# A change to a kernel

A Trainium2 kernel in Tile. Each change is traced through the code before it is run; then its result is given, and at the end why.

## The inputs

The reference program's inputs, by name, type and shape:

~~~text
x: float32 [16, 128, 256]
ctx_2048: float32 [16, 128, 256]
mask_BxS2_bk0: bool [16, 128]
L0_xattn_wq: float32 [256, 256]
L0_xattn_bq: float32 [256]
L0_xattn_wkv: float32 [512, 256]
L0_xattn_bkv: float32 [512]
L0_xattn_wp: float32 [256, 256]
L0_xattn_bp: float32 [256]
L0_ffn_attn_norm_w: float32 [256]
L0_ffn_q_w: float32 [2048, 256]
L0_ffn_k_w: float32 [512, 256]
L0_ffn_v_w: float32 [512, 256]
L0_ffn_o_w: float32 [256, 2048]
L0_ffn_q_norm_w: float32 [128]
L0_ffn_k_norm_w: float32 [128]
L0_ffn_ffn_norm_w: float32 [256]
L0_ffn_gate_w: float32 [8, 256]
L0_ffn_wg: float32 [8, 176, 256]
L0_ffn_wu: float32 [8, 176, 256]
L0_ffn_wd: float32 [8, 256, 176]
L1_ffn_w_gate: float32 [1024, 256]
L1_ffn_w_up: float32 [1024, 256]
L1_ffn_w_down: float32 [256, 1024]
L1_ffn_subln_weight: float32 [1024]
L2_xattn_q_w: float32 [256, 256]
L2_xattn_q_b: float32 [256]
L2_xattn_k_w: float32 [256, 256]
L2_xattn_k_b: float32 [256]
L2_xattn_v_w: float32 [256, 256]
L2_xattn_v_b: float32 [256]
L2_xattn_k_img_w: float32 [256, 256]
L2_xattn_k_img_b: float32 [256]
L2_xattn_v_img_w: float32 [256, 256]
L2_xattn_v_img_b: float32 [256]
L2_xattn_o_w: float32 [256, 256]
L2_xattn_o_b: float32 [256]
L2_xattn_norm_q_w: float32 [256]
L2_xattn_norm_k_w: float32 [256]
L2_xattn_norm_k_img_w: float32 [256]
L2_ffn_A: float32 [64, 16, 256]
L2_ffn_B: float32 [64, 256, 16]
L2_ffn_W: float32 [256, 256]
L2_ffn_bias: float32 [256]
L3_xattn_Wq: float32 [256, 256]
L3_xattn_bq: float32 [256]
L3_xattn_Wkv: float32 [256, 512]
L3_xattn_bkv: float32 [512]
L3_xattn_Wp: float32 [256, 256]
L3_xattn_bp: float32 [256]
L3_ffn_gate_w: float32 [8, 256]
L3_ffn_expert_gate: float32 [8, 176, 256]
L3_ffn_expert_up: float32 [8, 176, 256]
L3_ffn_expert_down: float32 [8, 256, 176]
L3_ffn_shared_gate: float32 [352, 256]
L3_ffn_shared_up: float32 [352, 256]
L3_ffn_shared_down: float32 [256, 352]
~~~

## The kernel

This version passes the check below. Parts that the changes do not touch are left out, as marked.

~~~python
from contextlib import contextmanager
import numpy as np
import concourse.bacc as bacc
import concourse.bass as bass
import concourse.tile as tile
from concourse import mybir
from concourse.bass_utils import run_bass_kernel_spmd
from concourse.masks import make_identity
F32 = mybir.dt.float32
BF16 = mybir.dt.bfloat16
F16 = mybir.dt.float16
I16 = mybir.dt.int16
# ... lines 13 to 16 left out
AX = mybir.AxisListType
PSUM = bass.MemoryType.PSUM
P = 128
NT = 16
D = 256
NH = 16
T = NT * P
# ... lines 24 to 26 left out
class Net:
# ... lines 28 to 31 left out
        self.ps = self.tag = None
        self.setup()
    def setup(self):
# ... lines 35 to 40 left out
        self.mhalf = c.tile([P, NH], F32, name="mhalf")
# ... lines 42 to 53 left out
        self.causal = c.tile([P, P], F32, name="causal")
        nc.gpsimd.memset(self.causal, 0.0)
        nc.gpsimd.affine_select(self.causal, self.causal, pattern=[[-1, P]], compare_op=ALU.is_ge,
                                fill=NEG, base=0, channel_multiplier=1)
        self.x = [c.tile([P, D], F32, name=f"x{t}", tag=f"x{t}") for t in range(NT)]
        self.ctxT = c.tile([P, 2, T], F32, name="ctxT")
    def load_x(self):
        for t in range(NT):
# ... lines 62 to 72 left out
    def rows(self, name, tag, cols=None):
        a = self.i[name]
        if cols is not None:
            a = a[cols]
        n = a.shape[0]
        t = self.w.tile([P, n], F32, name=f"r_{name}", tag=tag)
        self.nc.sync.dma_start(t, a.partition_broadcast(P))
        return t
    def cols(self, name, tag):
        n = self.i[name].shape[0] // P
        t = self.w.tile([P, n], F32, name=f"c_{name}", tag=tag)
        self.nc.sync.dma_start(t, self.i[name].rearrange("(c p) -> p c", p=P))
        return t
    @contextmanager
    def stream(self, name, bufs=2, small=3):
# ... lines 88 to 93 stand in the diff
    def s(self, n=1, name="sm", dtype=F32):
        return self.small.tile([P, n], dtype, name=name, tag=f"{name}{n}")
    @contextmanager
    def psum(self, **bufs):
        with self.tc.tile_pool(name="psum", bufs=1, space=PSUM) as self.ps:
            self.bufs = bufs
            yield
            self.ps = None
    def bank(self, shape, tag, name, dtype=F32):
        return self.ps.tile(shape, dtype, name=name, tag=tag, bufs=self.bufs[tag])
    def mm(self, shape, name="mm", dtype=F32):
        return self.bank(shape, self.tag or "mm", name, dtype)
    def tp(self, shape, name="tp", dtype=F32):
        return self.bank(shape, self.tag or ("tp" if "tp" in self.bufs else "mm"), name, dtype)
    def sc(self, shape, name="sc", dtype=F32):
        return self.bank(shape, "sc", name, dtype)
    def rpow(self, out, in_, scale, eps):
# ... lines 111 to 113 left out
        nc.gpsimd.tensor_scalar(v, in_, scale, eps, ALU.mult, ALU.add)
# ... lines 115 to 117 left out
        st = self.small.tile([P, 6], F32, name="ln_st", tag="ln_st")
        nc.vector.bn_stats(st, self.x[t])
        mv = self.small.tile([P, 2], F32, name="ln_mv", tag="ln_mv")
# ... lines 121 to 123 left out
        h = pool.tile([P, D], F32, name="ln_h", tag="ln_h")
        nc.vector.tensor_scalar(h, self.x[t], mv[:, 0:1], r, ALU.subtract, ALU.mult)
        return h
    def sumsq(self, in_, pool, n=D, junk=None):
# ... lines 128 to 130 left out
        self.nc.scalar.activation(junk, in_, AF.Square, accum_out=ss)
        return ss
    def transposed(self, src, n, pool, name, scale=None, shift=None, dtype=F32, tag=None, bufs=None):
        nc = self.nc
        out = pool.tile([P, n, P], dtype, name=name, tag=tag or name, **({"bufs": bufs} if bufs else {}))
        for j0 in range(0, n, 4):
            m = min(4, n - j0)
            ps = self.tp([P, m, P])
            for j in range(m):
                nc.tensor.transpose(ps[:, j, :], src[:, (j0 + j) * P:(j0 + j + 1) * P], self.ident)
            if scale is not None:
                for j in range(m):
                    nc.vector.tensor_scalar(out[:, j0 + j, :], ps[:, j, :],
                                            scale[:, j0 + j:j0 + j + 1], None, ALU.mult)
            elif shift is not None:
                nc.vector.tensor_scalar(out[:, j0:j0 + m, :], ps, shift, None, ALU.add)
            elif (j0 // 4) % 2 == 0:
                nc.scalar.copy(out[:, j0:j0 + m, :], ps)
            else:
                nc.vector.tensor_copy(out[:, j0:j0 + m, :], ps)
        return out
    def matmul_acc(self, ps, pairs):
        n = len(pairs)
        for j, (a, b) in enumerate(pairs):
            self.nc.tensor.matmul(ps, a, b, start=(j == 0), stop=(j == n - 1))
    def quant(self, src, n, pool, name, floor=1e-8):
        nc = self.nc
        am = self.s(1, "am")
        nc.vector.tensor_reduce(am, src, AX.X, ALU.max, apply_absolute_value=True)
        sc = self.s(1, "qs")
        nc.vector.tensor_scalar(sc, am, 1.0 / 127.0, floor, ALU.mult, ALU.max)
        r = self.s(1, "qr")
        nc.vector.reciprocal(r, sc)
        v = pool.tile([P, n], F32, name="qv", tag=f"qv{n}")
        nc.vector.tensor_scalar(v, src, r, MAGIC, ALU.mult, ALU.add)
# ... lines 166 to 172 stand in the diff
            nc.gpsimd.tensor_tensor(kx, kT[oc].unsqueeze(1).to_broadcast([P, 4, P]),
                                    self.hmask[:, hs].unsqueeze(2).to_broadcast([P, 4, P]), ALU.mult)
            ps = self.mm([P, 4, P], "scores")
            nc.tensor.matmul(ps, qT[:, oc, :], kx, start=True, stop=True)
            mx = self.s(4, "mx")
            nc.vector.tensor_reduce(mx, ps, AX.X, ALU.max)
# ... lines 179 to 184 stand in the diff
        rz = self.s(NH, "rz")
        nc.vector.reciprocal(rz, av[:, :, 16])
        o = pool.tile([P, NH, 16], F32, name="o", tag="o")
        nc.vector.tensor_tensor(o, av[:, :, 0:16], rz.unsqueeze(2).to_broadcast([P, NH, 16]), ALU.mult)
        return o.rearrange("p h d -> p (h d)")
    def values(self, ps, bias, pool):
        v = pool.tile([P, NH, 17], F32, name="v", tag="v")
        self.nc.gpsimd.memset(v[:, :, 16:17], 1.0)
        self.nc.vector.tensor_tensor(v[:, :, 0:16], ps.rearrange("p (h d) -> p h d", d=16),
                                     bias.rearrange("p (h d) -> p h d", d=16), ALU.add)
        return v
    def quant_weight(self, name, pool, tag):
        nc = self.nc
        w = self.load(name, [P, 2, D], "x1", "(c p) i -> p c i", p=P)
        am = self.s(2, "wam")
        nc.vector.tensor_reduce(am, w, AX.X, ALU.max, apply_absolute_value=True)
        s = self.s(2, "ws")
        nc.vector.tensor_scalar(s, am, 1.0 / 127.0, 1e-8, ALU.mult, ALU.max)
        r = self.s(2, "wr")
        nc.vector.reciprocal(r, s)
        v = pool.tile([P, 2, D], F32, name="wv", tag="wv")
        wT = self.w.tile([P, 2, D], BF16, name=f"{name}T", tag=f"{tag}T")
        sb = self.w.tile([P, D], F32, name=f"{name}s", tag=f"{tag}s")
        bc = pool.tile([P, 2, P], F32, name="wbc", tag="wbc")
        ps = self.tp([P, 2, D], "wtp")
        pb = self.mm([P, D], "wsb")
        for oc in range(2):
            nc.vector.tensor_scalar(v[:, oc, :], w[:, oc, :], r[:, oc:oc + 1], MAGIC, ALU.mult, ALU.add)
            for ic in range(2):
                nc.tensor.transpose(ps[:, ic, oc * P:(oc + 1) * P], v[:, oc, ic * P:(ic + 1) * P], self.ident)
            nc.vector.tensor_scalar(bc[:, oc, :], self.ones, s[:, oc:oc + 1], None, ALU.mult)
            nc.tensor.matmul(pb[:, oc * P:(oc + 1) * P], bc[:, oc, :], self.ident, start=True, stop=True)
        nc.vector.tensor_scalar(wT, ps, -MAGIC, None, ALU.add)
        nc.vector.tensor_copy(sb, pb)
        return wT, sb
    def l0_xattn_weights(self):
        w = {}
        with self.tc.tile_pool(name="l0x_q", bufs=1) as pool:
            w["q"], w["sq"] = self.quant_weight("L0_xattn_wq", pool, "l0q")
            w["p"], w["sp"] = self.quant_weight("L0_xattn_wp", pool, "l0p")
        w["kv"] = self.load("L0_xattn_wkvT", [P, 2, 512], "x2", "(c p) o -> p c o", p=P)
        w["bq"], w["bp"] = self.rows("L0_xattn_bq", "b0"), self.rows("L0_xattn_bp", "b1")
        w["bv"] = self.rows("L0_xattn_bkv", "b2", slice(D, 2 * D))
        w["bk"] = self.cols("L0_xattn_bkv", "bc0")
        return w
    def l0_xattn(self, t, w, pool):
        nc = self.nc
        ctx = [self.ctxT[:, ic, t * P:(t + 1) * P] for ic in range(2)]
        ps = self.mm([P, 2, P], "kT")
        for oc in range(2):
            self.matmul_acc(ps[:, oc, :], [(w["kv"][:, ic, oc * P:(oc + 1) * P], ctx[ic]) for ic in range(2)])
        kT = pool.tile([P, 2, P], F32, name="kT", tag="kT")
        for oc in range(2):
            nc.scalar.activation(kT[:, oc, :], ps[:, oc, :], AF.Identity, bias=w["bk"][:, oc:oc + 1])
        ps = self.mm([P, D])
        self.matmul_acc(ps, [(ctx[ic], w["kv"][:, ic, D:]) for ic in range(2)])
# ... lines 241 to 253 stand in the diff
        y = pool.tile([P, D], F32, name="y", tag="q")
        nc.vector.scalar_tensor_tensor(y, ps, so, w["sp"], ALU.mult, ALU.mult)
        nc.gpsimd.tensor_tensor(self.x[t], self.x[t], w["bp"], ALU.add)
        nc.gpsimd.tensor_tensor(self.x[t], self.x[t], y, ALU.add)
    def moe_weights(self, layer, ne):
        n, tail = divmod(ne * 176, P)
        wgu = self.load(f"{layer}_wgu", [P, 2, ne, 352], "mgu", "(c p) (e n) -> p c e n", p=P, n=352)
        wd = self.w.tile([P, n + (tail > 0), D], F32, name=f"w_{layer}_wd", tag="md")
        src = self.i[f"{layer}_wd"]
        self.nc.sync.dma_start(wd[:, :n, :], src[:n * P].rearrange("(c p) d -> p c d", p=P))
        if tail:
            self.nc.sync.dma_start(wd[:tail, n, :], src[n * P:])
        gate = self.load(f"{layer}_gateT", [P, 2, 8], "gate", "(c p) e -> p c e", p=P)
        return gate, wgu, wd
    def moe(self, hT, weights, ne, eps, pool, abufs=2):
# ... lines 269 to 272 left out
        ps = self.mm([P, 8], "logits")
        self.matmul_acc(ps, [(hT[:, ic, :], gate[:, ic, :]) for ic in range(2)])
        nm = self.s(1, "nm")
        nc.vector.tensor_reduce(nm, ps, AX.X, ALU.max, negate=True)
        p, z = self.s(8, "gp"), self.s(1, "gz")
        nc.scalar.activation(p, ps, AF.Exp, bias=nm, accum_out=z)
        rz = self.s(1, "grz")
        nc.vector.reciprocal(rz, z)
        nc.vector.tensor_scalar(p, p, rz, None, ALU.mult)
# ... lines 282 to 285 left out
        fidx = self.s(2, "gfidx")
        nc.vector.tensor_copy(fidx, idx[:, :2])
        den, w = self.s(1, "gden"), self.s(2, "gw")
        nc.vector.tensor_scalar(den, top[:, 0:1], top[:, 1:2], eps, ALU.add, ALU.add)
        nc.vector.reciprocal(den, den)
        nc.vector.tensor_scalar(w, top[:, :2], den, 0.5, ALU.mult, ALU.mult)
        comb, one = pool.tile([P, ne], F32, name="comb", tag="comb"), self.s(8, "gone")
        nc.vector.tensor_scalar(comb[:, :8], self.iota[:, :8], fidx[:, 0:1], w[:, 0:1], ALU.is_equal, ALU.mult)
        nc.vector.tensor_scalar(one, self.iota[:, :8], fidx[:, 1:2], w[:, 1:2], ALU.is_equal, ALU.mult)
        nc.vector.tensor_tensor(comb[:, :8], comb[:, :8], one, ALU.add)
        if ne > 8:
            nc.gpsimd.memset(comb[:, 8:], 0.5)
        n, tail = divmod(width, P)
        act = pool.tile([P, (n + (tail > 0)) * P], F32, name="act", tag="act", bufs=abufs)
# ... lines 300 to 305 stand in the diff
            nc.scalar.activation(a, gu[:, :inner], AF.Tanh, scale=0.5)
# ... lines 307 to 312 stand in the diff
        if tail:
            pairs.append((aT[:tail, n, :], wd[:tail, n, :]))
        self.matmul_acc(out, pairs)
        return out
    def l0_ffn_weights(self, pool):
        nc, w = self.nc, {}
        w["q"] = self.load("L0_ffn_qT", [P, 2, 2048], "wa", "(c p) n -> p c n", p=P)
        w["kv"] = self.load("L0_ffn_kvT", [P, 2, 1024], "wc", "(c p) n -> p c n", p=P)
        w["o"] = self.load("L0_ffn_oT", [P, 16, D], "wb", "(c p) n -> p c n", p=P)
        w["an"], w["fn"] = self.cols("L0_ffn_attn_norm_w", "bc1"), self.cols("L0_ffn_ffn_norm_w", "bc2")
        qn, kn = self.rows("L0_ffn_q_norm_w", "b3"), self.rows("L0_ffn_k_norm_w", "b4")
        cs = self.load("rope", [P, 2, 64], "rope", pool=pool)
        ct, st = (pool.tile([P, 2, P], F32, name=n, tag=n) for n in ("ct", "st"))
        for j, n in enumerate((qn, kn)):
# ... lines 327 to 332 left out
        w["moe"] = self.moe_weights("L0_ffn", 8)
        return w
    def rotated(self, ps, w, j, pool):
        nc = self.nc
        x = ps.rearrange("p (h d) -> p h d", d=P)
        rot = pool.tile([P, 4, P], F32, name="rot", tag="rot")
        nc.scalar.activation(rot, x, AF.Square)
        s, n = self.s(4, "s4"), self.s(4, "n4")
        nc.vector.tensor_reduce(s, rot, AX.X, ALU.add)
        self.rpow(n, s, 1.0 / P, 1e-6)
        r = pool.tile([P, 4, P], F32, name="r", tag="r")
        rot = pool.tile([P, 4, P], F32, name="rot", tag="rot")
        ct, st = (w[c][:, j, :].unsqueeze(1).to_broadcast([P, 4, P]) for c in ("ct", "st"))
        nc.vector.tensor_tensor(r, x, ct, ALU.mult)
        nc.vector.tensor_tensor(rot[:, :, :64], x[:, :, 64:], st[:, :, :64], ALU.mult)
# ... lines 348 to 354 stand in the diff
        ss, n = self.sumsq(h, pool, junk=hn), self.s(1, "n")
# ... lines 356 to 427 stand in the diff
        with tc.tile_pool(name="l1x_w", bufs=1) as wp, tc.tile_pool(name="l1x", bufs=2) as pool:
            mask = wp.tile([P, NT, P], U8, name="mask", tag="mask")
            nc.sync.dma_start(mask, self.i["mask"].partition_broadcast(P))
            for t in range(NT):
                ctx = self.load("ctx", [P, D], "ctx", pool=pool, src=self.i["ctx"][t])
                m = pool.tile([P, P], F32, name="m", tag="m")
                nc.gpsimd.tensor_copy(m, mask[:, t, :])
                valid = self.s(1, "valid")
                nc.vector.tensor_reduce(valid, m, AX.X, ALU.max)
                neg = pool.tile([P, P], F32, name="neg", tag="neg")
                nc.gpsimd.tensor_scalar(neg, m, -1.0, -NEG, ALU.add, ALU.mult)
                h = self.layernorm(t, pool)
                hT = self.transposed(h, 2, pool, "hT")
                ps = self.mm([P, P], "scores")
                self.matmul_acc(ps, [(hT[:, c, :], self.ctxT[:, c, t * P:(t + 1) * P]) for c in range(2)])
# ... lines 443 to 445 left out
                nm, z, rz = self.s(1, "nm"), self.s(1, "z"), self.s(1, "rz")
                nc.vector.tensor_reduce(nm, s, AX.X, ALU.max, negate=True)
                nc.scalar.activation(s, s, AF.Exp, bias=nm, accum_out=z)
                nc.vector.reciprocal(rz, z)
                nc.vector.tensor_tensor(rz, rz, valid, ALU.mult)
                pT = self.transposed(s, 1, pool, "pT")
                ps = self.mm([P, D], "read")
                nc.tensor.matmul(ps, pT[:, 0, :], ctx, start=True, stop=True)
                nc.vector.scalar_tensor_tensor(self.x[t], ps, rz, self.x[t], ALU.mult, ALU.add)
    def l1_ffn(self):
        nc, tc = self.nc, self.tc
        W = 1024
        subln = self.rows("L1_ffn_subln_weight", "b4k")
        with tc.tile_pool(name="l1f", bufs=2) as pool:
# ... lines 460 to 463 left out
            for j, w in enumerate(raw):
                nc.vector.tensor_reduce(sums[:, j:j + 1], w, AX.XY, ALU.add, apply_absolute_value=True)
            ps = self.mm([P, 3], "wtot")
# ... lines 467 to 470 left out
            nc.vector.reciprocal(r, mean)
            tern = []
            for j, w in enumerate(raw):
# ... lines 474 to 478 left out
                tern.append(q)
            wg, wu, wd = tern
            for t in range(NT):
                h = self.layernorm(t, pool)
                sx, hT = self.quant(h, D, pool, "hT", 1e-5 / 127.0)
                gate, up = self.sc([P, W], "gate"), self.sc([P, W], "up")
                for ps, w in ((gate, wg), (up, wu)):
                    for n in range(0, W, 512):
                        self.matmul_acc(ps[:, n:n + 512], [(hT[:, c, :], w[:, c, n:n + 512]) for c in range(2)])
                cg, cu = self.s(1, "cg"), self.s(1, "cu")
                nc.vector.tensor_scalar(cg, sx, mean[:, 0:1], None, ALU.mult)
                nc.vector.tensor_scalar(cu, sx, mean[:, 1:2], None, ALU.mult)
                relu = pool.tile([P, W], F32, name="relu", tag="relu")
                nc.scalar.activation(relu, gate, AF.Relu, scale=cg)
# ... lines 493 to 495 left out
                ss, n = self.sumsq(a, pool, W), self.s(1, "n")
                self.rpow(n, ss, 1.0 / W, 1e-6)
                nc.vector.scalar_tensor_tensor(a, a, n, subln, ALU.mult, ALU.mult)
                sa, aT = self.quant(a, W, pool, "aT", 1e-5 / 127.0)
                ps = self.mm([P, D], "down")
                self.matmul_acc(ps, [(aT[:, c, :], wd[:, c, :]) for c in range(8)])
                cd = self.s(1, "cd")
                nc.vector.tensor_scalar(cd, sa, mean[:, 2:3], None, ALU.mult)
                nc.vector.scalar_tensor_tensor(self.x[t], ps, cd, self.x[t], ALU.mult, ALU.add)
    def l2_xattn(self):
        nc, tc = self.nc, self.tc
        qw = self.load("L2_xattn_qT", [P, 2, D], "x1", "(c p) n -> p c n", p=P)
        kvw = self.load("L2_xattn_kvT", [P, 2, 2 * D], "x2", "(c p) n -> p c n", p=P)
        ow = self.load("L2_xattn_oT", [P, 2, D], "x3", "(c p) n -> p c n", p=P)
# ... lines 510 to 516 stand in the diff
                k = pool.tile([P, D], F32, name="k", tag="k")
                nc.vector.tensor_tensor(k, ps[:, :D], kb, ALU.add)
                ss, n = self.sumsq(k, pool), self.s(1, "n")
                self.rpow(n, ss, 1.0 / D, 1e-6)
                nc.gpsimd.tensor_scalar(k, k, n, None, ALU.mult)
                kT = self.transposed(k, 2, pool, "kT", scale=kn)
                h = self.layernorm(t, pool)
                hT = self.transposed(h, 2, pool, "hT")
                ps = self.mm([P, D], "q")
                self.matmul_acc(ps, [(hT[:, c, :], qw[:, c, :]) for c in range(2)])
                q = pool.tile([P, D], F32, name="q", tag="q")
                nc.vector.tensor_tensor(q, ps, qb, ALU.add)
                ss, qs = self.sumsq(q, pool), self.s(1, "qs")
# ... lines 530 to 541 stand in the diff
        aw = self.load("L2_ffn_AT", [P, 2, A * R], "wc", "(c p) n -> p c n", p=P)
        bw = self.load("L2_ffn_B", [P, 8, D], "md", "(c p) n -> p c n", p=P)
        ww = self.load("L2_ffn_WT", [P, 2, D], "x1", "(c p) n -> p c n", p=P)
        bias = self.rows("L2_ffn_bias", "b0")
        with tc.tile_pool(name="l2f", bufs=2) as pool:
            for t in range(NT):
                h = self.layernorm(t, pool)
                hT = self.transposed(h, 2, pool, "hT")
                vecs = self.sc([P, A, R], "vecs")
                flat = vecs.rearrange("p a r -> p (a r)")
                for n in range(0, A * R, 512):
                    self.matmul_acc(flat[:, n:n + 512], [(hT[:, c, :], aw[:, c, n:n + 512]) for c in range(2)])
                sq = pool.tile([P, A, R], F32, name="sq", tag="sq")
                nc.scalar.activation(sq, vecs, AF.Square)
                ss = pool.tile([P, A], F32, name="ss", tag="ss")
                nc.vector.tensor_reduce(ss, sq, AX.X, ALU.add)
# ... lines 558 to 565 left out
                rb = routes.unsqueeze(2).to_broadcast([P, A, R])
# ... lines 567 to 569 left out
                nc.vector.tensor_reduce(v, z.rearrange("p a r -> p r a"), AX.X, ALU.add)
                nc.vector.tensor_scalar(v, v, 1.0 / (K * K), None, ALU.mult)
                z = pool.tile([P, A, R], F32, name="z", tag="z")
                nc.gpsimd.tensor_tensor(z, rb, v.unsqueeze(1).to_broadcast([P, A, R]), ALU.mult)
                zT = self.transposed(z.rearrange("p a r -> p (a r)"), 8, pool, "zT")
                ps = self.mm([P, D], "out")
                self.matmul_acc(ps, [(hT[:, c, :], ww[:, c, :]) for c in range(2)]
                                + [(zT[:, c, :], bw[:, c, :]) for c in range(8)])
                nc.gpsimd.tensor_tensor(self.x[t], self.x[t], bias, ALU.add)
                nc.vector.tensor_tensor(self.x[t], ps, self.x[t], ALU.add)
    def quant_heads(self, src, pool):
        nc = self.nc
        v = src.rearrange("p (h d) -> p h d", d=16)
        am, sc, r = self.s(NH, "ham"), self.s(NH, "hs"), self.s(NH, "hr")
        nc.vector.tensor_reduce(am, v, AX.X, ALU.max, apply_absolute_value=True)
        nc.vector.tensor_scalar(sc, am, 1.0 / 127.0, 1e-8, ALU.mult, ALU.max)
        nc.vector.reciprocal(r, sc)
        nc.gpsimd.tensor_tensor(v, v, r.unsqueeze(2).to_broadcast([P, NH, 16]), ALU.mult)
        nc.gpsimd.tensor_scalar(src, src, MAGIC, None, ALU.add)
        return v, sc
    def transposed_heads(self, src, out):
        ps = self.tp([P, 8, P], "htp", BF16)
        for j in range(8):
            self.nc.tensor.transpose(ps[:, j, :], src[:, 2 * j:2 * j + 2, :].rearrange("p h d -> p (h d)"), self.identb)
        self.nc.scalar.copy(out, ps)
    def l3_kv(self):
# ... lines 596 to 604 left out
        v = self.w.tile([P, NT, D], BF16, name="v_int", tag="wc")
        sv = self.w.tile([P, 2], F32, name="sv", tag="sv")
        with tc.tile_pool(name="l3k", bufs=2) as pool, tc.tile_pool(name="l3v", bufs=1) as vp:
            for t in range(NT):
                ps = self.mm([P, D], "k")
# ... lines 610 to 614 left out
                nc.vector.tensor_tensor(kh, kh, sk.unsqueeze(2).to_broadcast([P, NH, 16]), ALU.mult)
                parts = pool.tile([P, NH, 64], BF16, name="parts", tag="parts")
# ... lines 617 to 624 left out
            for oc in range(2):
                for n in range(0, T, 512):
                    ps = self.mm([P, 512], "vT")
                    self.matmul_acc(ps, [(kvw[:, c, D + oc * P:D + (oc + 1) * P], self.ctxT[:, c, n:n + 512])
                                         for c in range(2)])
                    nc.scalar.activation(vT[:, oc, n:n + 512], ps, AF.Identity, bias=vb[:, 2 + oc:3 + oc])
            am, r = self.s(2, "vam"), self.s(2, "vr")
            nc.vector.tensor_reduce(am, vT, AX.X, ALU.max, apply_absolute_value=True)
            nc.vector.tensor_scalar(sv, am, 1.0 / 127.0, 1e-8, ALU.mult, ALU.max)
            nc.vector.reciprocal(r, sv)
            vi = vp.tile([P, 2, T], BF16, name="vi", tag="vi")
            for oc in range(2):
                nc.vector.tensor_scalar(vT[:, oc, :], vT[:, oc, :], r[:, oc:oc + 1], MAGIC, ALU.mult, ALU.add)
                nc.gpsimd.tensor_scalar(vi[:, oc, :], vT[:, oc, :], -MAGIC, None, ALU.add)
            for t in range(0, NT, 4):
                ps = self.tp([P, 4, D], "vtp", BF16)
                for j in range(4):
                    for oc in range(2):
                        nc.tensor.transpose(ps[:, j, oc * P:(oc + 1) * P],
                                            vi[:, oc, (t + j) * P:(t + j + 1) * P], self.identb)
                nc.scalar.copy(v[:, t:t + 4, :], ps)
        return qw, ow, qb, ob, kst, v, sv
    def l3_xattn(self, qw, ow, qb, ob, kst, v, sv):
        nc, tc = self.nc, self.tc
        LAG = 4
        E = mybir.EngineType
        with (tc.tile_pool(name="l3x", bufs=2) as pool, tc.tile_pool(name="l3p", bufs=3) as pp,
              tc.tile_pool(name="l3t", bufs=LAG + 1) as tp):
            st = {}
            def norm(t):
                s = self.small.tile([P, 6], F32, name="ln_st", tag="ln_st")
                nc.vector.bn_stats(s, self.x[t])
                mv = self.small.tile([P, 2], F32, name="ln_mv", tag="ln_mv")
# ... lines 658 to 664 left out
            def turn_h(t):
                st["hT"] = self.transposed(st["h"], 2, pool, "hT")
            def project_q(t):
                st["q"] = self.mm([P, D], "q")
                self.matmul_acc(st["q"], [(st["hT"][:, c, :], qw[:, c, :]) for c in range(2)])
            def bias_q(t):
# ... lines 671 to 674 left out
                am, s4, r, sq = self.s(NH, "ham"), self.s(NH, "hs4"), self.s(NH, "hr"), self.s(NH, "hs")
                nc.vector.tensor_reduce(am, v, AX.X, ALU.max, apply_absolute_value=True)
                nc.vector.tensor_scalar(s4, am, 1.0 / 127.0, 4e-8, ALU.mult, ALU.max)
                nc.vector.reciprocal(r, s4)
                nc.vector.tensor_scalar(sq, s4, 0.25, None, ALU.mult)
                nc.gpsimd.tensor_tensor(v, v, r.unsqueeze(2).to_broadcast([P, NH, 16]), ALU.mult)
                nc.gpsimd.tensor_scalar(q, q, MAGIC, None, ALU.add)
                qi = pool.tile([P, NH, 64], BF16, name="qi", tag="qi")
# ... lines 683 to 686 left out
            def turn_q(t):
                st["qT", t] = pool.tile([P, 8, P], BF16, name="qT", tag="qT")
                self.transposed_heads(st["qi"], st["qT", t])
            def divide(t):
                rz, z = self.s(NH, "rz"), st.pop(("z", t))
                nc.vector.tensor_reduce(rz, z, AX.X, ALU.add)
                nc.vector.reciprocal(rz, rz)
                nc.vector.tensor_scalar(rz, rz, 2.0 ** 24, None, ALU.mult)
                st["o"] = pool.tile([P, NH, 16], F32, name="o", tag="o")
                nc.vector.tensor_tensor(st["o"], st.pop(("av", t)), rz.unsqueeze(2).to_broadcast([P, NH, 16]), ALU.mult)
                nc.gpsimd.tensor_tensor(self.x[t], self.x[t], ob, ALU.add)
            def turn_o(t):
                ps = st["oTp"] = self.mm([P, 2, P], "oTp")
# ... lines 700 to 702 left out
            def scale_o(t):
                st["oT"] = pool.tile([P, 2, P], F32, name="oT", tag="oT")
                for c in range(2):
                    nc.vector.tensor_scalar(st["oT"][:, c, :], st["oTp"][:, c, :], sv[:, c:c + 1], None, ALU.mult)
            def project_o(t):
                st["out"] = self.mm([P, D], "out")
                self.matmul_acc(st["out"], [(st["oT"][:, c, :], ow[:, c, :]) for c in range(2)])
            def residual(t):
                nc.vector.tensor_tensor(self.x[t], st["out"], self.x[t], ALU.add)
            def scores(u, q):
                t, hd = divmod(u, NH)
                j, rows = hd // 2, slice(64 * (hd % 2), 64 * (hd % 2) + 64)
                ps = st["s", u, q] = self.bank([P, 512], "piece", "piece")
                nc.tensor.matmul(ps, st["qT", t][rows, j, :], kst[q // 2][rows, j, 512 * (q % 2):512 * (q % 2) + 512],
                                 start=True, stop=True)
            def peak(u, q):
                if q == 0:
                    st["nm", u] = self.s(4, "nm")
                nc.vector.tensor_reduce(st["nm", u][:, q:q + 1], st["s", u, q], AX.X, ALU.max, negate=True)
            def exponentials(u):
                t, hd = divmod(u, NH)
                if hd == 0:
                    st["z", t] = pool.tile([P, NH, 4], F32, name="z", tag="z")
                nb, sq = self.s(1, "nb"), st["sq", t][:, hd:hd + 1]
                nc.vector.tensor_reduce(nb, st.pop(("nm", u)), AX.X, ALU.min)
                nc.vector.tensor_scalar(nb, nb, sq, LN255, ALU.mult, ALU.add)
                p = pp.tile([P, T], I16, name="p", tag="p")
                for q in range(4):
                    nc.scalar.activation(p[:, 512 * q:512 * q + 512], st.pop(("s", u, q)), AF.Exp, bias=nb, scale=sq,
                                         accum_out=st["z", t][:, hd, q:q + 1])
                pT = st["pT", u] = tp.tile([P, NT, P], I16, name="pT", tag="pT")
                nc.sync.dma_start_transpose(pT, p)
            def values(u):
                t, hd = divmod(u, NH)
                if hd == 0:
                    st["av", t] = self.bank([P, NH, 16], "av", "av")
                pb = st.pop(("pT", u)).bitcast(F16)
                for c in range(NT):
                    nc.tensor.matmul(st["av", t][:, hd, :], pb[:, c, :], v[:, c, hd * 16:(hd + 1) * 16],
                                     start=(c == 0), stop=(c == NT - 1))
            next_tile = {0: norm, 1: norm_apply, 2: turn_h, 3: project_q, 4: bias_q, 10: turn_q}
            last_tile = {LAG: divide, LAG + 1: turn_o, LAG + 2: scale_o, LAG + 3: project_o, LAG + 4: residual}
            N = NT * NH
            with tc.manual_schedule(engines={E.PE, E.DVE, E.Activation, E.Pool, E.SP}):
                for f in next_tile.values():
                    f(0)
                for q in range(2):
                    scores(0, q)
                peak(0, 0)
                peak(0, 1)
                for u in range(N + NH):
                    t, hd = divmod(u, NH)
                    if u < N:
                        for q in (2, 3):
                            scores(u, q)
                            peak(u, q)
                        exponentials(u)
                    if 0 <= u - LAG < N:
                        values(u - LAG)
                    if u + 1 < N:
                        for q in range(2):
                            scores(u + 1, q)
                    if t + 1 < NT and hd in next_tile:
                        next_tile[hd](t + 1)
                    if t > 0 and hd in last_tile:
                        last_tile[hd](t - 1)
                    if u + 1 < N:
                        for q in range(2):
                            peak(u + 1, q)
    def l3_ffn(self):
# ... lines 773 to 784 stand in the diff
        self.load_x()
        if "l0" in layers:
            with self.tc.tile_pool(name="w0", bufs=1) as self.w:
                self.l0()
        with self.tc.tile_pool(name="w1", bufs=1) as self.w:
            self.rest([n for n in layers if n != "l0"])
        if layers[-1] != "l3_ffn":
            for t in range(NT):
                self.nc.sync.dma_start(self.out[t], self.x[t])
    def rest(self, layers):
        for name in layers:
            if name == "l3_ffn":
                self.l3_ffn()
            elif name == "l3_xattn":
                with self.psum(mm=2, tp=2, sc=2):
                    kv = self.l3_kv()
# ... lines 801 to 807 stand in the diff
        tc.tile_pool(name="const", bufs=1) as const,
        tc.tile_pool(name="small", bufs=3) as small,
    ):
        Net(tc, (const, small), ins, out).run(layers)
def layouts(a):
    f = {k: np.asarray(v) for k, v in a.items()}
    d = {"x": f["x"], "ctxT": f["ctx_2048"].reshape(T, D).T}
    for n in ("wq", "wp", "bq", "bp", "bkv"):
        d[f"L0_xattn_{n}"] = f[f"L0_xattn_{n}"]
    d["L0_xattn_wkvT"] = f["L0_xattn_wkv"].T
    freqs = 1.0 / np.float32(1e6) ** (np.arange(0, P, 2, dtype=np.float32) / np.float32(P))
    angle = np.outer(np.arange(P, dtype=np.float32), freqs)
    d["rope"] = np.stack([np.cos(angle), np.sin(angle)], axis=1)
    for n in ("attn_norm_w", "ffn_norm_w", "q_norm_w", "k_norm_w"):
# ... lines 822 to 850 left out
def kernel(layers=Net.LAYERS, **inputs):
# ... lines 852 to 857 left out
    out = nc.dram_tensor("out", (NT, P, D), F32, kind="ExternalOutput").ap()
# ... lines 859 to 862 left out
~~~

## The check

Each version is built for the chip and then run in the instruction-level simulator with its race detector on. The run must end, and the outputs must be finite and agree with the reference within bounds. A version can fail by a data race, a semaphore race, a deadlock, NaN or inf, wrong values, a read of memory that it has not written, or a refusal by the build. The simulator fills memory that was never written with NaN and refuses most reads of bytes that still belong to an earlier tile. Tile gives a tile its slot at its first write; tiles of one tag take their slots in the order in which the code first writes them, while other ready work may be reordered; a deadlock over slots is found when the kernel is built. The race detector takes semaphore waits and drains, with what follows from them, as order. Queue order serves between TensorE's matmuls and transposes, except in the row-tile case below; on another engine it does not order a compute instruction's write after an earlier compute instruction's read, whatever the distance. It also counts as data races, when nothing orders them, two engines on one PSUM bank and 32-partition quadrant, reads included; two matmuls from different row tiles of one tiling mode into one bank and quadrant; and two Pool instructions in which different Q7 cores both read or both write the same 16 partitions, the cores being counted from each operand's start partition. A wait on an engine's compute instruction covers its earlier compute instructions. Most reads of SBUF or PSUM bytes last written under another tensor's name are refused, padding included.

## Change 1, to the kernel above

~~~diff
--- before.py
+++ after.py
@@ -88,6 +88,22 @@
         with (self.tc.tile_pool(name=name, bufs=bufs) as pool,
               self.tc.tile_pool(name=f"{name}_s", bufs=small) as sm):
             yield pool, sm, name
+    def side_by_side(self, starts):
+        running, step = [], 0
+        while running or any(k >= step for k in starts):
+            running += [(st, make(self.enter(st))) for st, make in starts.get(step, ())]
+            still = []
+            for st, gen in running:
+                self.enter(st)
+                try:
+                    next(gen)
+                    still.append((st, gen))
+                except StopIteration:
+                    pass
+            running, step = still, step + 1
+    def run_all(self, gen):
+        for _ in gen:
+            pass
     def enter(self, stream):
         pool, self.small, self.tag = stream
         return pool
@@ -166,7 +182,7 @@
         return sc, self.transposed(v, n // P, pool, name, shift=-MAGIC, dtype=BF16)
     def attention(self, qT, kT, v, scale, pool):
         nc = self.nc
-        av = self.mm([P, NH, 17], "av")
+        av = self.bank([P, NH, 17], "av", "av")
         for g in range(4):
             oc, hs = g // 2, slice(4 * (g % 2), 4 * (g % 2) + 4)
             kx = pool.tile([P, 4, P], F32, name="kx", tag="kx", bufs=2)
@@ -179,6 +195,7 @@
             p = pool.tile([P, 4, P], F32, name="p", tag="p", bufs=2)
             nc.vector.tensor_tensor(p, ps, mx.unsqueeze(2).to_broadcast([P, 4, P]), ALU.subtract)
             nc.scalar.activation(p, p, AF.Exp, scale=scale)
+            yield
             pT = self.transposed(p.rearrange("p h k -> p (h k)"), 4, pool, "pT", bufs=2)
             for h in range(4):
                 nc.tensor.matmul(av[:, 4 * g + h, :], pT[:, h, :], v[:, 4 * g + h, :], start=True, stop=True)
@@ -241,13 +258,15 @@
         v = self.values(ps, w["bv"], pool)
         h = self.layernorm(t, pool)
         sx, hT = self.quant(h, D, pool, "hT")
+        yield
         ps = self.mm([P, D])
         self.matmul_acc(ps, [(hT[:, ic, :], w["q"][:, ic, :]) for ic in range(2)])
         q = pool.tile([P, D], F32, name="q", tag="q")
         nc.vector.scalar_tensor_tensor(q, ps, sx, w["sq"], ALU.mult, ALU.mult)
         nc.gpsimd.tensor_tensor(q, q, w["bq"], ALU.add)
         qT = self.transposed(q, 2, pool, "qT")
-        o = self.attention(qT, [kT[:, oc, :] for oc in range(2)], v, 0.25, pool)
+        yield
+        o = yield from self.attention(qT, [kT[:, oc, :] for oc in range(2)], v, 0.25, pool)
         so, oT = self.quant(o, D, pool, "oT")
         ps = self.mm([P, D])
         self.matmul_acc(ps, [(oT[:, ic, :], w["p"][:, ic, :]) for ic in range(2)])
@@ -300,6 +319,8 @@
         if tail:
             nc.gpsimd.memset(act[:, width:], 0.0)
         for e in range(ne):
+            if e % 2 == 0:
+                yield
             gu = self.mm([P, 2 * inner], "gu")
             self.matmul_acc(gu, [(hT[:, ic, :], wgu[:, ic, e, :]) for ic in range(2)])
             a = pool.tile([P, inner], F32, name="ma", tag="ma")
@@ -307,6 +328,7 @@
             nc.vector.scalar_tensor_tensor(a, a, 1.0, gu[:, :inner], ALU.add, ALU.mult)
             nc.vector.scalar_tensor_tensor(act[:, e * inner:(e + 1) * inner], a, comb[:, e:e + 1], gu[:, inner:],
                                            ALU.mult, ALU.mult)
+        yield
         aT = self.transposed(act, n + (tail > 0), pool, "actT", bufs=abufs)
         out = self.mm([P, D], "moe")
         pairs = [(aT[:, c, :], wd[:, c, :]) for c in range(n)]
@@ -348,7 +370,7 @@
         nc.vector.tensor_tensor(rot[:, :, 64:], x[:, :, :64], st[:, :, 64:], ALU.mult)
         nc.gpsimd.tensor_tensor(r, r, rot, ALU.add)
         return r, n
-    def l0_attention(self, t, w, pool):
+    def l0_keys(self, t, w, tiles, pool):
         nc = self.nc
         h = self.layernorm(t, pool)
         hn = pool.tile([P, D], F32, name="hn", tag="hn")
@@ -356,72 +378,83 @@
         self.rpow(n, ss, 1.0 / D, 1e-6)
         nc.vector.tensor_scalar(hn, h, n, None, ALU.mult)
         hT = self.transposed(hn, 2, pool, "hT", scale=w["an"])
-        ps = self.mm([P, 512], "k")
+        yield
+        ps = self.bank([P, 512], "aq", "k")
         self.matmul_acc(ps, [(hT[:, c, :], w["kv"][:, c, :512]) for c in range(2)])
         r, n = self.rotated(ps, w, 1, pool)
         nc.gpsimd.tensor_tensor(r, r, n.unsqueeze(2).to_broadcast([P, 4, P]), ALU.mult)
-        kT = self.transposed(r.rearrange("p h d -> p (h d)"), 4, pool, "kT")
-        ps = self.mm([P, 512], "v")
+        ps = self.bank([P, 512], "aq", "v")
         self.matmul_acc(ps, [(hT[:, c, :], w["kv"][:, c, 512:]) for c in range(2)])
         v = pool.tile([P, 512], F32, name="v", tag="v")
         nc.scalar.copy(v, ps)
-        proj = self.mm([P, D], "oproj")
-        for g in range(4):
-            ps = self.mm([P, 512], "q")
-            self.matmul_acc(ps, [(hT[:, c, :], w["q"][:, c, g * 512:(g + 1) * 512]) for c in range(2)])
-            r, n = self.rotated(ps, w, 0, pool)
-            qT = self.transposed(r.rearrange("p h d -> p (h d)"), 4, pool, "qT")
-            qs, nb, z = self.s(4, "qs"), self.s(4, "nb"), self.s(4, "z")
-            nc.gpsimd.tensor_scalar(qs, n, P ** -0.5, None, ALU.mult)
-            ps = self.mm([P, 4, P], "scores")
-            for j in range(4):
-                nc.tensor.matmul(ps[:, j, :], qT[:, j, :], kT[:, g, :], start=True, stop=True)
-            s = pool.tile([P, 4, P], F32, name="s", tag="s")
-            nc.vector.tensor_tensor(s, ps, self.causal.unsqueeze(1).to_broadcast([P, 4, P]), ALU.add)
-            nc.vector.tensor_reduce(nb, s, AX.X, ALU.max, negate=True)
-            nc.vector.tensor_tensor(nb, nb, qs, ALU.mult)
-            for j in range(4):
-                nc.scalar.activation(s[:, j, :], s[:, j, :], AF.Exp, bias=nb[:, j:j + 1],
-                                     scale=qs[:, j:j + 1], accum_out=z[:, j:j + 1])
-            rz = self.s(4, "rz")
-            nc.vector.reciprocal(rz, z)
-            nc.gpsimd.tensor_tensor(s, s, rz.unsqueeze(2).to_broadcast([P, 4, P]), ALU.mult)
-            pT = self.transposed(s.rearrange("p h k -> p (h k)"), 4, pool, "pT")
-            ps = self.mm([P, 4, P], "oT")
-            nc.tensor.matmul(ps, v[:, g * P:(g + 1) * P], pT, start=True, stop=True)
-            oT = pool.tile([P, 4, P], F32, name="oT", tag="oT")
-            nc.scalar.copy(oT, ps)
-            for j in range(4):
-                c = 4 * g + j
-                nc.tensor.matmul(proj, oT[:, j, :], w["o"][:, c, :], start=(c == 0), stop=(c == 15))
-        hid = pool.tile([P, D], F32, name="hid", tag="hid")
-        nc.vector.tensor_tensor(hid, proj, h, ALU.add)
-        nc.gpsimd.tensor_tensor(self.x[t], self.x[t], hid, ALU.add)
-        return hid
-    def l0_moe(self, t, hid, w, pool):
-        nc = self.nc
+        yield
+        kT = self.transposed(r.rearrange("p h d -> p (h d)"), 4, pool, "kT")
+        tiles[t] = h, hT, kT, v
+    def l0_group(self, t, g, w, tiles, pool):
+        nc = self.nc
+        h, hT, kT, v = tiles[t]
+        ps = self.bank([P, 512], "aq", "q")
+        self.matmul_acc(ps, [(hT[:, c, :], w["q"][:, c, g * 512:(g + 1) * 512]) for c in range(2)])
+        r, n = self.rotated(ps, w, 0, pool)
+        qs, nb, z, rz = self.s(4, "qs"), self.s(4, "nb"), self.s(4, "z"), self.s(4, "rz")
+        nc.gpsimd.tensor_scalar(qs, n, P ** -0.5, None, ALU.mult)
+        qT = self.transposed(r.rearrange("p h d -> p (h d)"), 4, pool, "qT")
+        yield
+        ps = self.bank([P, 4, P], "as", "scores")
+        for j in range(4):
+            nc.tensor.matmul(ps[:, j, :], qT[:, j, :], kT[:, g, :], start=True, stop=True)
+        s = pool.tile([P, 4, P], F32, name="s", tag="s")
+        nc.vector.tensor_tensor(s, ps, self.causal.unsqueeze(1).to_broadcast([P, 4, P]), ALU.add)
+        nc.vector.tensor_reduce(nb, s, AX.X, ALU.max, negate=True)
+        nc.vector.tensor_tensor(nb, nb, qs, ALU.mult)
+        for j in range(4):
+            nc.scalar.activation(s[:, j, :], s[:, j, :], AF.Exp, bias=nb[:, j:j + 1],
+                                 scale=qs[:, j:j + 1], accum_out=z[:, j:j + 1])
+        nc.vector.reciprocal(rz, z)
+        nc.gpsimd.tensor_tensor(s, s, rz.unsqueeze(2).to_broadcast([P, 4, P]), ALU.mult)
+        yield
+        pT = self.transposed(s.rearrange("p h k -> p (h k)"), 4, pool, "pT")
+        ps = self.mm([P, 4, P], "oT")
+        nc.tensor.matmul(ps, v[:, g * P:(g + 1) * P], pT, start=True, stop=True)
+        oT = pool.tile([P, 4, P], F32, name="oT", tag="oT")
+        nc.scalar.copy(oT, ps)
+        if g == 0:
+            tiles["proj"] = self.bank([P, D], "ap", "oproj")
+        proj = tiles["proj"]
+        for j in range(4):
+            c = 4 * g + j
+            nc.tensor.matmul(proj, oT[:, j, :], w["o"][:, c, :], start=(c == 0), stop=(c == 15))
+        if g == 3:
+            hid = tiles["hid", t] = pool.tile([P, D], F32, name="hid", tag="hid")
+            nc.vector.tensor_tensor(hid, proj, h, ALU.add)
+            nc.gpsimd.tensor_tensor(self.x[t], self.x[t], hid, ALU.add)
+    def l0_moe(self, t, w, tiles, pool):
+        nc = self.nc
+        hid = tiles["hid", t]
         hn = pool.tile([P, D], F32, name="hn", tag="hn")
         ss, n = self.sumsq(hid, pool, junk=hn), self.s(1, "n")
         self.rpow(n, ss, 1.0 / D, 1e-6)
         nc.vector.tensor_scalar(hn, hid, n, None, ALU.mult)
         hT = self.transposed(hn, 2, pool, "hT", scale=w["fn"])
-        out = self.moe(hT, w["moe"], 8, 1e-9, pool, 1)
+        out = yield from self.moe(hT, w["moe"], 8, 1e-9, pool, 1)
         nc.vector.tensor_tensor(self.x[t], out, self.x[t], ALU.add)
     @contextmanager
     def l0_weights(self, pool):
         self.tag = "x"
         yield self.l0_xattn_weights(), self.l0_ffn_weights(pool)
     def l0(self):
-        with self.tc.tile_pool(name="l0w", bufs=1) as wp, self.psum(x=2, a=4, m=2), self.l0_weights(wp) as (wx, wf), (
+        with self.tc.tile_pool(name="l0w", bufs=1) as wp, self.psum(x=1, av=1, aq=1, a=1, **{"as": 1}, ap=1, m=2), self.l0_weights(wp) as (wx, wf), (
                 self.stream("x", bufs=1, small=2)) as sx, self.stream("a") as sa, self.stream("m", small=2) as sm:
-            hid = {}
-            for t in range(NT + 2):
-                if t >= 2:
-                    self.l0_moe(t - 2, hid.pop(t - 2), wf, self.enter(sm))
-                if 1 <= t <= NT:
-                    hid[t - 1] = self.l0_attention(t - 1, wf, self.enter(sa))
-                if t < NT:
-                    self.l0_xattn(t, wx, self.enter(sx))
+            tiles = {}
+            starts = {}
+            for t in range(NT):
+                starts.setdefault(4 * t, []).append((sx, lambda p, t=t: self.l0_xattn(t, wx, p)))
+                starts.setdefault(4 * t + 8, []).append((sa, lambda p, t=t: self.l0_keys(t, wf, tiles, p)))
+                for g in range(4):
+                    starts.setdefault(4 * t + 11 + g, []).append(
+                        (sa, lambda p, t=t, g=g: self.l0_group(t, g, wf, tiles, p)))
+                starts.setdefault(4 * t + 17, []).append((sm, lambda p, t=t: self.l0_moe(t, wf, tiles, p)))
+            self.side_by_side(starts)
         self.tag, self.small = None, self.small0
     def l1_xattn(self):
         nc, tc = self.nc, self.tc
@@ -510,7 +543,7 @@
         qb, kb, vb, ob = (self.rows(f"L2_xattn_{n}_b", f"b{j}") for j, n in enumerate(("q", "k_img", "v_img", "o")))
         qn, kn = self.cols("L2_xattn_norm_q_w", "bc0"), self.cols("L2_xattn_norm_k_img_w", "bc1")
         with tc.tile_pool(name="l2x", bufs=2) as pool:
-            for t in range(NT):
+            def tile(t):
                 ps = self.mm([P, 2 * D], "kv")
                 self.matmul_acc(ps, [(self.ctxT[:, c, t * P:(t + 1) * P], kvw[:, c, :]) for c in range(2)])
                 v = self.values(ps[:, D:], vb, pool)
@@ -530,12 +563,14 @@
                 self.rpow(qs, ss, 1.0 / D, 1e-6)
                 nc.gpsimd.tensor_scalar(qs, qs, 0.25, None, ALU.mult)
                 qT = self.transposed(q, 2, pool, "qT", scale=qn)
-                o = self.attention(qT, [kT[:, c, :] for c in range(2)], v, qs, pool)
+                o = yield from self.attention(qT, [kT[:, c, :] for c in range(2)], v, qs, pool)
                 oT = self.transposed(o, 2, pool, "oT")
                 ps = self.mm([P, D], "out")
                 self.matmul_acc(ps, [(oT[:, c, :], ow[:, c, :]) for c in range(2)])
                 nc.gpsimd.tensor_tensor(self.x[t], self.x[t], ob, ALU.add)
                 nc.vector.tensor_tensor(self.x[t], ps, self.x[t], ALU.add)
+            for t in range(NT):
+                self.run_all(tile(t))
     def l2_ffn(self):
         nc, tc = self.nc, self.tc
         A, R, K = 64, 16, 4
@@ -773,12 +808,13 @@
         moe_w = self.moe_weights("L3_ffn", 10)
         with self.psum(m=8), self.stream("m") as st:
             pool = self.enter(st)
-            for t in range(NT):
+            def tile(t):
                 h = self.layernorm(t, pool)
                 hT = self.transposed(h, 2, pool, "hT")
-                out = self.moe(hT, moe_w, 10, 1e-20, pool)
+                out = yield from self.moe(hT, moe_w, 10, 1e-20, pool)
                 self.nc.vector.tensor_tensor(self.x[t], out, self.x[t], ALU.add)
                 self.nc.sync.dma_start(self.out[t], self.x[t])
+            self.side_by_side({5 * t: [(st, lambda p, t=t: tile(t))] for t in range(NT)})
         self.tag, self.small = None, self.small0
     LAYERS = ("l0", "l1_xattn", "l1_ffn", "l2_xattn", "l2_ffn", "l3_xattn", "l3_ffn")
     def run(self, layers):
@@ -801,7 +837,7 @@
                 with self.psum(mm=1, av=1, piece=6):
                     self.l3_xattn(*kv)
             else:
-                with self.psum(mm=2, tp=2, sc=2):
+                with self.psum(mm=2, tp=2, **({"av": 1, "sc": 1} if name == "l2_xattn" else {"sc": 2})):
                     getattr(self, name)()
 def build(tc, ins, out, layers=Net.LAYERS):
     with (
~~~

### Trace

1. The diff in order.
   - `side_by_side`, `run_all`: host-side interleaving of generators, which sets the order in which instructions are written.
   - `attention`: `av` moves to PSUM tag `av`; one `yield` per `g`.
   - `l0_xattn`: a `yield` after `quant` and one after `qT`, then `yield from` attention. It uses SBUF pool `x` and PSUM tag `x`.
   - `moe`: a `yield` every second expert and one before `actT`.
   - `l0_attention` is split into `l0_keys` and `l0_group`, with PSUM tags `aq`, `as`, `a`, `ap`; `l0_moe` reads `tiles`.
   - `l0`: PSUM becomes x=1, av=1, aq=1, a=1, as=1, ap=1, m=2; starts at steps 4t, 4t+8, 4t+11+g and 4t+17.
   - `l2_xattn`: generator run whole per tile; PSUM av=1, sc=1.
   - `l3_ffn`: tiles started every 5 steps.

2. PSUM totals. `l0` asks for 1+1+1+1+1+1+2 = 8 banks, and the Trainium skill's PSUM page gives 8 banks of 2 KiB per partition. `av` is 16·17·4 = 1088 bytes, one bank. A `[P, 512]` F32 tile is 2048 bytes, one bank. `l2_xattn` has tiles of the tags `mm`, `tp` and `av` only, 2+2+1 = 5. All fit.

3. `quant_weight` under tag `x` with one bank: do `ps` ("wtp") and `pb` ("wsb") block each other? `ps` is written first, by the oc=0 transposes. The first `pb` matmul must wait until `ps` is released. The rest of `ps`'s work is the oc=1 transposes, which need `v[:, 1, :]`, and `nc.vector.tensor_scalar(wT, ps, -MAGIC, None, ALU.add)`. None of it reads `pb`. That work is ready and may move ahead of the blocked matmul, so `ps` finishes and `pb` gets the bank. `bc` is one tile holding both halves and needs no slot from `pb`. No cycle here.

4. Host schedule of stream `x`. `l0_xattn` has yields after `quant`, after `qT`, and four inside attention, giving seven segments. For tile 0:
   - step 0: `kT`, `v`, `hT`
   - step 1: `q`, `qT`
   - step 2: g0 scores and exp
   - step 3: g0 `pT` and AV, g1 scores
   - step 4: g1 `pT` and AV, g2 scores
   - step 5: g2 `pT` and AV, g3 scores
   - step 6: g3 `pT` and AV, `oT`, output.

   Tile 1 starts at step 4·1 = 4. New generators are appended to `running`, so at step 4 tile 0's segment comes first and tile 1's segment 0 follows. Two tiles thus overlap during steps 4 to 6. The stream is `self.stream("x", bufs=1, small=2)`: one slot for each SBUF tag of pool `x` that gives no `bufs` of its own. `kx`, `p` and `pT` have `bufs=2`; `kT`, `v`, `hT`, `q`, `qT` have one.

5. Order of first writes on PSUM tag `x` (one bank), since `enter` sets `self.tag` to "x" and both `mm` and `tp` use it.
   - step 4, tile 0: `tp` for g1's `pT`, then scores g2
   - step 4, tile 1: "kT", then the value projection `ps = self.mm([P, D])`, then the `hT` transposes
   - step 5, tile 0: `tp` for g2's `pT`, scores g3
   - step 5, tile 1: q, `qT` transposes
   - step 6, tile 0: `tp` for g3's `pT`, and the rest.

   Tiles of one tag are first written in this order, so each holder must be able to finish without anything later in the list.

6. Does tile 1's "kT" bank finish? Its two `AF.Identity` activations write SBUF `kT`, whose one slot tile 0 holds until its last `kx` is built from `kT[oc]`. That is g3's `kx`, written at step 5. It needs a `kx` slot of two: the one used by g1, freed by scores g1, which come earlier on tag `x`. The Pool multiply reads `kT` and `hmask` and touches no PSUM, so it may be moved forward. Tile 0's `kT` is then released and tile 1's "kT" bank empties. This one closes.

7. Does tile 1's value-projection bank finish? Its reader is in `values`: `nc.vector.tensor_tensor(v[:, :, 0:16], ps.rearrange(...), ...)`, after `memset(v[:, :, 16:17], 1.0)`. The tile comes from `pool.tile([P, NH, 17], F32, name="v", tag="v")`, one slot. Tile 0's `v` holds it, and is read by `nc.tensor.matmul(av[:, 4 * g + h, :], pT[:, h, :], v[:, 4 * g + h, :], ...)` for g = 0..3. Its release waits for the four matmuls of g3, in step 6.

8. Can tile 0 reach g3's matmuls while the bank is held? g2's matmuls need g2's `pT`, transposed into `self.tp([P, m, P])` on tag `x`, first written in step 5. g3's scores and `pT` need the same tag later still. All are behind tile 1's value projection in the tag's order, and the only bank belongs to that projection until `values` has read it. The chain is:
   - bank `x` (tile 1 projection) waits for the add into tile 1's `v`;
   - that add waits for SBUF slot `v`;
   - the slot waits for tile 0's g2 and g3 AV matmuls;
   - those wait for `pT` through bank `x`, after the projection.

   That is a cycle. Could reordering break it? The work that frees `v` itself needs the bank, and its first write cannot overtake the projection's. The move of `av` to its own tag does not help, since `pT` and scores stay on `x`.

9. Was the cycle present before? There the whole `l0_xattn(t)` was written before `l0_xattn(t + 1)`, so all uses of tile t's `v` and its banks preceded the next tile's on the tag. The interleaving at distance 4 against a life of 7 segments is what creates it. It arises at t=0/1, and again for every later pair up to t=14/15.

10. Other places, briefly. `l0_keys` has three segments, steps 8 to 10, so `tiles[0]` is set before `l0_group(0, 0)` starts at step 11. `hid` is set in group 3's last segment, step 14+2 = 16, before `l0_moe` at 17. `proj` is begun at g=0's last segment, step 13, and read at 16; tile 1's begins at 17. In `l2_xattn`, `run_all` drains each generator, so its tiles do not interleave.

11. Weighing. `l0` is the first layer in `LAYERS`. The cycle of step 8 rests on printed lines: one `x` bank, one `v` slot, tag order. No data timing enters it. The forecast is a deadlock over slots, found when the kernel is built, before any value is compared.

Verdict before the run: it deadlocks (chance of passing: 4 in 100).

### Result

The version deadlocked.

~~~text
DeadlockException: Deadlock detected!
Tile v_355 (needed by I-356, InstMemset from kernel.py::209) is waiting for a slot of tag 'v' (without tag= or offset=, a tile's tag is its name) of pool 'x' (bufs=1); all of that tag's slots are held by v_257.
Tile ln_h_823 (needed by I-824, InstTensorScalarPtr from kernel.py::141) is waiting for a slot of tag 'ln_h' (without tag= or offset=, a tile's tag is its name) of pool 'x' (bufs=1); all of that tag's slots are held by ln_h_543.
Tile ln_mv_1795 (needed by I-1796, InstBNStatsAggregate from kernel.py::137) is waiting for a slot of tag 'ln_mv' (without tag= or offset=, a tile's tag is its name) of pool 'x_s' (bufs=2); all of that tag's slots are held by ln_mv_1264, ln_mv_817.
Tile ln_st_2945 (needed by I-2946, InstBNStats from kernel.py::135) is waiting for a slot of tag 'ln_st' (without tag= or offset=, a tile's tag is its name) of pool 'x_s' (bufs=2); all of that tag's slots are held by ln_st_1793, ln_st_2369.
Tile kx_468 (needed by I-469, InstTensorTensor from kernel.py::189) is waiting for a slot of tag 'kx' (without tag= or offset=, a tile's tag is its name) of pool 'x' (bufs=2); all of that tag's slots are held by kx_392, kx_448.
Tile tp_377 (needed by I-378, InstMatmult from kernel.py::156) is waiting for a slot of tag 'x' of pool 'psum' (bufs=1); all of that tag's slots are held by mm_352.
If the tiles on a line above must be live at the same time, raise bufs= for their tag or give some of them another tag.
  line 895, in kernel: with tile.TileContext(nc) as tc:
~~~

## Trying a fix

Step 8 found this cycle: v_355 is tile 1's `v`, v_257 is tile 0's, mm_352 is the value projection, and tp_377 waits on the single `x` bank. Writing `v` after tile 0's last segment cures it in the space already taken.

~~~diff
--- before.py
+++ after.py
@@ -254,7 +254,4 @@
         for oc in range(2):
             nc.scalar.activation(kT[:, oc, :], ps[:, oc, :], AF.Identity, bias=w["bk"][:, oc:oc + 1])
-        ps = self.mm([P, D])
-        self.matmul_acc(ps, [(ctx[ic], w["kv"][:, ic, D:]) for ic in range(2)])
-        v = self.values(ps, w["bv"], pool)
         h = self.layernorm(t, pool)
         sx, hT = self.quant(h, D, pool, "hT")
@@ -267,4 +264,7 @@
         qT = self.transposed(q, 2, pool, "qT")
         yield
+        ps = self.mm([P, D])
+        self.matmul_acc(ps, [(ctx[ic], w["kv"][:, ic, D:]) for ic in range(2)])
+        v = self.values(ps, w["bv"], pool)
         o = yield from self.attention(qT, [kT[:, oc, :] for oc in range(2)], v, 0.25, pool)
         so, oT = self.quant(o, D, pool, "oT")
~~~

Tile 1's projection now falls in step 6, after tile 0's g3 matmuls and output, so one `v` slot suffices; its first reader comes in step 7. The seven segments and both memory totals stay the same. `kT` still relies on g3's Pool multiply moving forward, which needs no bank. The `a` and `m` streams, recounted over their steps, close with their slots. A race or slot cycle in the left-out lines remains the main risk. Chance of passing: 87 in 100.

The patched version passed the check.

The run confirms that with one `v` slot and one `x` bank the build orders `l0` and the check's run stays clean; it does not show the program on a chip. The patch cures the fault: tile 1's projection no longer holds the bank while tile 0 still needs it for `pT`. It gives up writing the value projection two segments early. `kT` keeps one slot over the same overlap and needed no mending.

## Why change 1 failed

The deciding rule is the one the check states: tiles of one tag are first written in the order in which the code writes them, so ready work on another tile cannot take the bank first. In the kernel before the change each `l0_xattn(t, ...)` was written whole before the next, which kept every reader of a tile's `v` ahead of the next tile's projection.

On a chip. The build stops while the instructions are being ordered, so no program exists and nothing reaches a chip.

The trace in hindsight. No step needs changing for the result. Steps 7 and 8 decided it and hold. Recounted: two yields in `l0_xattn` and four in attention make seven segments; tile 1 starts in the step of tile 0's segment 4, counted from 0. The message also fits step 6: no `kT` tile waits and kx_448 has its slot, and the patched version passed with `kT` still on one slot. Step 3's doubt is settled, since the build got past the weights with one bank. Step 9's later pairs were not reached in the failing build; in the patched version they all passed. Step 10's counts for the other streams agree with that pass.

To carry over. When whole-tile code is cut into interleaved generators, count how many tiles are live in each one-slot tag, and check whether draining a shared PSUM bank needs a slot that the older tile frees only through later tiles of that same bank's tag.
